# A change to a kernel

A Trainium2 kernel in Tile. Each change is traced through the code before it is run; then its result is given, and at the end why.

## The inputs

From the reference program:

~~~python
kernel_name = 'mk_gnn_resnorm_d2_gnn_r8_10e588'
~~~

The reference program's inputs, by name, type and shape:

~~~text
x: float32 [2500, 256]
src: int32 [82500]
dst: int32 [82500]
edge_type_8: int32 [82500]
edge_weight1: float32 [82500, 1]
L0_gnn_basis: float32 [2, 8, 256, 256]
L0_gnn_coeff: float32 [2, 8, 8]
L0_gnn_bias: float32 [2, 256]
L1_gnn_W_in: float32 [256, 256]
L1_gnn_b_in: float32 [256]
L1_gnn_W_agg: float32 [3, 256, 256]
L1_gnn_W_self: float32 [3, 256, 256]
L1_gnn_b_hid: float32 [3, 256]
L1_gnn_W_out: float32 [256, 256]
L1_gnn_b_out: float32 [256]
~~~

## The kernel

This version passes the check below. Parts that the changes do not touch are left out, as marked.

~~~python
import math
from contextlib import ExitStack
import numpy as np
import concourse.bass as bass
import concourse.tile as tile
from concourse import mybir
from concourse._compat import with_exitstack
F32 = mybir.dt.float32
F16 = mybir.dt.float16
F8 = mybir.dt.float8e4
U8 = mybir.dt.uint8
I32 = mybir.dt.int32
AF = mybir.ActivationFunctionType
OP = mybir.AluOpType
AX = mybir.AxisListType
PSUM = bass.MemoryType.PSUM
DRAM = bass.MemoryType.DRAM
P = 128
N = 2500
E = 82500
D = 256
R = 8
B = 8
EPS = 1e-5
NCH = -(-E // P)
LAST = E - (NCH - 1) * P
NT = -(-N // P)
TRI = [(0, 7), (2, 12), (5, 16)]
QUI = [(0, 7), (2, 12), (5, 16), (9, 20), (12, 25)]
TW, QW = 16, 25
NTRI, NQUI = NCH // 3, NCH // 5
assert NTRI * 3 == NCH and NQUI * 5 == NCH
GT = 8
NG = -(-NTRI // GT)
NKEY = -(-NTRI // 4) * 4
NKEYA = -(-NQUI // 2) * 2
NSL = -(-NCH // 4) * 4
NPAD = N + 28
DB = 512
NDB = -(-N // DB)
SC = 32.0
SW = 256.0
SN = 256.0
MARGIN = 4.8
GA = 15
SA = 6
HA = 10
CA = 4
GAP = 36
LAGA = 34
PARTS = [(0, 6), (6, 12), (12, 16)]
WHOLE, WP = 6.4, 4
BATCH = [(366, 8), (442, 14), (584, 6)]
PICKS = [range(100, 630, 26), [*range(12, 330, 29), *range(345, 600, 42)]]
PICK_ACT = [(), ()]
PSTEP = 1.1
PLEAD = int(NT * PSTEP) + 7
HEAD0 = 90
EARLY_SELF = [(j, o, 448 + 14 * (2 * j + o)) for j in range(3) for o in range(2)] + [(3, 0, 656), (3, 1, 659)]
def rows_of(t):
    return min(P, N - t * P)
def group_tiles():
    mean = E / N
    def dev(e):
        t = e / E
        return MARGIN * math.sqrt((E - N) * t * (1 - t)) + 40
    lo, hi = [], []
    for g in range(NG):
        e0, e1 = g * GT * 3 * P, min((g + 1) * GT * 3 * P, E) - 1
        lo.append(max(0, math.floor((e0 - dev(e0)) / mean) - 1) // P)
        hi.append((min(N, math.ceil((e1 + dev(e1)) / mean) + 2) - 1) // P)
    return lo, hi
TLO, THI = group_tiles()
NB = len(TRI) + len(QUI) + 1
NF = 2 * NT + 2 * NB + 3
def shape_constants():
    g = np.arange(NCH) // (GT * 3)
    crow = np.stack([np.array(TLO)[g] * P, np.array(THI)[g] * P])
    p = np.arange(P)
    ccol = np.concatenate([(p % TW)[:, None], (p[:, None] % 16 == np.arange(16)[None, :])], 1)
    cmax = np.array([b for _, b in TRI] + [b for _, b in QUI] + [P])
    cmin = np.array([a for a, _ in TRI] + [a for a, _ in QUI] + [0])
    return crow.astype(np.float32), ccol.astype(np.float32), np.concatenate([cmin, cmax]).astype(np.float32)
def bcast_rows(ap, n):
    return bass.AP(tensor=ap.tensor, offset=ap.offset, ap=[[0, P], [1, n]])
class Steps:
    def __init__(self):
        self.work = {}
        self.now = -1
    def at(self, step, fn, *args):
        assert step > self.now
        self.work.setdefault(step, []).append((fn, args))
    def soon(self, steps, fn, *args):
        self.work.setdefault(self.now + steps, []).insert(0, (fn, args))
    def run_until(self, step):
        while self.now < step:
            self.now += 1
            for fn, args in self.work.pop(self.now, ()):
                fn(*args)
def layernorm(nc, pool, y, n, eps):
    st = pool.tile([P, nc.vector.BN_STATS_DIM], F32, name="st")
    nc.vector.bn_stats(st[:n], y[:n])
    mv = pool.tile([P, nc.vector.BN_AGGR_DIM], F32, name="mv")
    nc.vector.bn_aggr(mv[:n], st[:n])
    sd = pool.tile([P, 1], F32, name="sd")
    nc.scalar.activation(sd[:n], mv[:n, 1:2], AF.Sqrt, bias=eps[:n])
    nc.vector.reciprocal(sd[:n], sd[:n])
    nc.vector.tensor_scalar(y[:n], y[:n], mv[:n, 0:1], sd[:n], op0=OP.subtract, op1=OP.mult)
def general(ctx, tc, x, srcT, dstT, etT, nrmT, basis, coeff, bias, w_in, b_in, w_agg, w_self, b_hid,
            w_out, b_out, out, x_d, h_d, x1_d):
    nc = tc.nc
    one = ctx.enter_context(tc.tile_pool(name="g_one", bufs=1))
    two = ctx.enter_context(tc.tile_pool(name="g_two", bufs=2))
    ps_s = ctx.enter_context(tc.tile_pool(name="g_ps_s", bufs=1, space=PSUM))
    ps_o = ctx.enter_context(tc.tile_pool(name="g_ps_o", bufs=1, space=PSUM))
    H = NT // 2
    iota = one.tile([P, H * P], F32, name="g_iota")
    nc.gpsimd.iota(iota, pattern=[[1, H * P]], base=0, channel_multiplier=0,
                   allow_small_or_imprecise_dtypes=True)
    iop = one.tile([P, 1], F32, name="g_iop")
    nc.gpsimd.iota(iop, pattern=[[0, 1]], base=0, channel_multiplier=1,
                   allow_small_or_imprecise_dtypes=True)
    ident = one.tile([P, P], F32, name="g_ident")
    nc.vector.tensor_scalar(ident, iota[:, :P], iop, None, op0=OP.is_equal)
    eps = one.tile([P, 1], F32, name="g_eps")
    nc.vector.memset(eps, EPS)
    zero = one.tile([P, 2 * D], F32, name="g_zero")
    nc.vector.memset(zero, 0.0)
    ones = one.tile([P, D], F32, name="g_ones")
    nc.vector.memset(ones, 1.0)
    src = one.tile([P, NCH], I32, name="g_src")
    nc.sync.dma_start(src, srcT)
    rel = one.tile([P, NCH], I32, name="g_rel")
    nc.sync.dma_start(rel, etT)
    dst_i = one.tile([P, NCH], I32, name="g_dsti")
    nc.sync.dma_start(dst_i, dstT)
    nrm = one.tile([P, NCH], F32, name="g_nrm")
    nc.sync.dma_start(nrm, nrmT)
    dst = one.tile([P, NCH], F32, name="g_dst")
    nc.vector.tensor_copy(dst, dst_i)
    srcf = one.tile([P, NCH], F32, name="g_srcf")
    nc.vector.tensor_copy(srcf, src)
    srcr = one.tile([P, NCH], I32, name="g_srcr")
    nc.vector.tensor_scalar(srcr, src, float(R), None, op0=OP.mult)
    nc.vector.tensor_add(rel, srcr, rel)
    W0 = one.tile([P, 2, 2, R, D], F32, name="g_W0")
    cb = one.tile([P, B, 2, R], F32, name="g_cb")
    for b in range(B):
        nc.sync.dma_start(cb[:, b], bcast_rows(coeff[16 * b], 2 * R).rearrange("p (l r) -> p l r", l=2))
    for l in range(2):
        for h in range(2):
            for b in range(B):
                bs = two.tile([P, D], F32, name="g_bs")
                nc.sync.dma_start(bs, basis[l, b, h * P:(h + 1) * P])
                for r in range(R):
# ... lines 156 to 161 left out
    W1 = one.tile([P, len(mats), 2, D], F32, name="g_W1")
# ... lines 163 to 165 left out
    bb = one.tile([P, len(rows), D], F32, name="g_bb")
    for k, m in enumerate(rows):
        nc.sync.dma_start(bb[:, k], bcast_rows(m, D))
    deg = one.tile([P, NT], F32, name="g_deg")
    def transposed(y, n):
        pt = ps_o.tile([P, 2, P], F32, name="g_pt")
        for f in range(2):
            nc.tensor.transpose(pt[:, f, :n], y[:n, f * P:(f + 1) * P], ident[:n, :n])
        yT = two.tile([P, 2, P], F32, name="g_yT")
        nc.vector.tensor_copy(yT[:, :, :n], pt[:, :, :n])
        return yT
    def segment_sum(table, ix, seg, weights, finish):
        for half in range(2):
            acc = ps_s.tile([P, H // 2, 2 * D], F32, name="g_acc")
            for k in range(H // 2):
                nc.tensor.matmul(acc[:, k], zero[:, :P], zero, start=True, stop=False, skip_group_check=True)
            def chunk(c, n):
                m = two.tile([P, 3], F32, name="g_m")
# ... lines 184 to 189 left out
                if table is not None:
                    o = two.tile([P, 1], I32, name="g_o")
                    nc.vector.tensor_copy(o[:n], ix[:n, c])
                    v = two.tile([P, D], F32, name="g_v")
# ... lines 194 to 196 left out
                S = two.tile([P, H, P], F32, name="g_S")
                nc.vector.tensor_scalar(S[:n].rearrange("p a b -> p (a b)"), iota[:n], m[:n, 0:1], m[:n, 1:2],
                                        op0=OP.is_equal, op1=OP.mult)
                for k in range(H):
                    nc.tensor.matmul(acc[:, k // 2, (k % 2) * D:(k % 2 + 1) * D], S[:n, k], v[:n],
                                     start=False, stop=False, skip_group_check=True)
            with tc.For_i(0, NCH - 1, 1) as i:
                chunk(bass.ds(i, 1), P)
# ... lines 205 to 207 left out
    def project(h):
        for t in range(NT):
            n = rows_of(t)
            y = two.tile([P, D], F32, name="g_y")
            nc.sync.dma_start(y[:n], h[t * P:t * P + n])
            yT = transposed(y, n)
            xr = two.tile([P, R, D], F32, name="g_xr")
            for r in range(0, R, 2):
                po = ps_o.tile([P, 2, D], F32, name="g_po")
# ... lines 217 to 221 left out
    def product(ins, n, b):
        po = ps_o.tile([P, D], F32, name="g_pm")
        for k, (yT, m) in enumerate(ins):
            for f in range(2):
                nc.tensor.matmul(po[:n], yT[:, f, :n], W1[:, m, f], start=(k + f == 0),
                                 stop=(k == len(ins) - 1 and f == 1))
        z = two.tile([P, D], F32, name="g_z")
        nc.vector.tensor_add(z[:n], po[:n], bb[:n, b])
        return z
    def end_rel(t, acc):
        n = rows_of(t)
        y = two.tile([P, D], F32, name="g_y")
# ... lines 234 to 238 left out
        xt = two.tile([P, D], F32, name="g_xt")
# ... lines 240 to 248 left out
    def end_degree(t, acc):
        nc.vector.tensor_scalar(deg[:, t:t + 1], acc[:, 0:1], 1.0, None, op0=OP.max)
    segment_sum(None, None, srcf, False, end_degree)
    nc.vector.reciprocal(deg, deg)
    def end_mean(t, acc):
        n = rows_of(t)
        y = two.tile([P, D], F32, name="g_y")
        nc.vector.tensor_scalar(y[:n], acc[:n], deg[:n, t:t + 1], None, op0=OP.mult)
        aT = transposed(y, n)
        xt = two.tile([P, D], F32, name="g_xt")
# ... lines 259 to 266 left out
        xt = two.tile([P, D], F32, name="g_xt")
# ... lines 268 to 271 left out
    for layer in range(3):
        segment_sum(h_d[(layer + 1) % 2], dst_i, srcf, False, end_mean)
@with_exitstack
def gnn_kernel(ctx, tc, x, srcT, dstT, etT, nrmT, dst3, dst5, dst5q, dstk, srcr, crow, ccol, cbnd,
# ... lines 276 to 278 left out
    dram = ctx.enter_context(tc.tile_pool(name="dram", bufs=1, space=DRAM))
    wr_d = dram.tile([2, 2, R, D, D], F16, name="wr_d")
    h1_d = dram.tile([N, D], F32, name="h1_d")
    x1_d = dram.tile([N, D], F32, name="x1_d")
    h2_d = dram.tile([N, D], F32, name="h2_d")
    xr_d = dram.tile([N, R, D], F32, name="xr_d")
    part_d = dram.tile([NDB, 2, P, DB], F32, name="part_d")
    self_d = dram.tile([NDB, 2, P, DB], F32, name="self_d")
    ideg_d = dram.tile([1, N], F32, name="ideg_d")
    xs_d = dram.tile([N, 2 * D], F16, name="xs_d")
    fl = ctx.enter_context(tc.tile_pool(name="fl", bufs=1, side="right"))
    ok = fl.tile([P, NF], F32, name="ok")
    bad = fl.tile([P, 1], I32, name="bad")
# ... lines 292 to 295 left out
    with tc.tile_pool(name="end", bufs=1) as end, tc.tile_pool(name="ps_end", bufs=1, space=PSUM) as ps_end:
        one = end.tile([P, P], F32, name="one")
        nc.vector.memset(one, 1.0)
        s = end.tile([P, 1], F32, name="s")
        nc.vector.reduce_sum(s, ok, axis=AX.X)
        ps = ps_end.tile([P, 1], F32, name="ps")
# ... lines 302 to 308 left out
def fast_path(ctx, tc, x, srcT, dstT, etT, nrmT, dst3, dst5, dst5q, dstk, srcr, crow, ccol, cbnd,
# ... lines 310 to 312 left out
    keep = ctx.enter_context(tc.tile_pool(name="keep", bufs=1, side="right"))
    AT = keep.tile([P, NT, NPAD], F8, name="AT")
    ATu = AT.bitcast(U8)
    ATi = AT.bitcast(I32)
    both = [keep.tile([P, NT, 2, D], F16, name="both%d" % k) for k in range(2)]
    ATz = AT.rearrange("p a b -> p (a b)").bitcast(F32)
    const = ctx.enter_context(tc.tile_pool(name="const", bufs=1))
    l0 = ctx.enter_context(ExitStack())
    edge = l0.enter_context(tc.tile_pool(name="edge", bufs=1))
    idx = edge.tile([P, NCH], I32, name="idx")
    HEAD = 48
    nc.sync.dma_start(idx[:, :HEAD], srcT[:, :HEAD])
    ident = const.tile([P, P], F32, name="ident")
    iota = const.tile([P, P], F32, name="iota")
    nc.gpsimd.iota(iota, pattern=[[1, P]], base=0, channel_multiplier=0,
                   allow_small_or_imprecise_dtypes=True)
    iotah = const.tile([P, P], F16, name="iotah")
    iota4 = const.tile([P, P, 4], F16, name="iota4")
    iop = const.tile([P, 1], F32, name="iop")
    nc.gpsimd.iota(iop, pattern=[[0, 1]], base=0, channel_multiplier=1,
                   allow_small_or_imprecise_dtypes=True)
    nc.scalar.activation(const.tile([P, 1], F32, name="root"), iop, AF.Sqrt)
    nodes = const.tile([P, NT], F32, name="nodes")
    nc.gpsimd.iota(nodes, pattern=[[P, NT]], base=-(N // 2), channel_multiplier=1,
                   allow_small_or_imprecise_dtypes=True)
    minus = const.tile([P, NT], F32, name="minus")
    one_c = const.tile([P, 1], F32, name="one_c")
    ccs = const.tile([P, 17], F32, name="ccs")
    eps = const.tile([P, 1], F32, name="eps")
    ones = const.tile([P, P], F16, name="ones")
    id16 = const.tile([P, P], F16, name="id16")
    sws = const.tile([2, P], F16, name="sws")
    b2 = const.tile([2, 3, D], F16, name="b2")
    gpool = l0.enter_context(tc.tile_pool(name="gpool", bufs=GA + 2))
    cpool = l0.enter_context(tc.tile_pool(name="cpool", bufs=6))
    h4pool = l0.enter_context(tc.tile_pool(name="h4pool", bufs=7))
    apool = l0.enter_context(tc.tile_pool(name="apool", bufs=2))
    rpool = l0.enter_context(tc.tile_pool(name="rpool", bufs=2))
    ps_a = l0.enter_context(tc.tile_pool(name="ps_a", bufs=2, space=PSUM))
    ps_t = l0.enter_context(tc.tile_pool(name="ps_t", bufs=1, space=PSUM))
    ps_acc = l0.enter_context(tc.tile_pool(name="ps_acc", bufs=2, space=PSUM))
    ps_h = l0.enter_context(tc.tile_pool(name="ps_h", bufs=1, space=PSUM))
    hpool = l0.enter_context(tc.tile_pool(name="hpool", bufs=2))
    nrm = edge.tile([P, NCH], F32, name="nrm")
    key = edge.tile([P, 3, NKEY], F16, name="key")
    key32 = edge.tile([P, HEAD0], F32, name="key32")
    bk = edge.tile([P, NG], F32, name="bk")
    W = edge.tile([P, 2, 2, R, D], F16, name="W")
    l01 = ExitStack()
    build = l01.enter_context(tc.tile_pool(name="build", bufs=1))
    spool = l01.enter_context(tc.tile_pool(name="spool", bufs=SA + 5))
    bwork = l01.enter_context(tc.tile_pool(name="bwork", bufs=8))
    ps_b = l01.enter_context(tc.tile_pool(name="ps_b", bufs=2, space=PSUM))
    iota2 = build.tile([P, NT * 13, 2], F16, name="iota2")
    nc.gpsimd.iota(iota2, pattern=[[1, NT * 13], [0, 2]], base=0, channel_multiplier=0,
                   allow_small_or_imprecise_dtypes=True)
    nrml = build.tile([P, NCH], F32, name="nrml")
    sl = build.tile([P, NSL], F16, name="sl")
    keyA = build.tile([P, 5, NKEYA], F16, name="keyA")
    bq = build.tile([1, NQUI], I32, name="bq")
    bmx = build.tile([P, NB], F32, name="bmx")
    bmn = build.tile([P, NB], F32, name="bmn")
    def mode(layer, c):
        if c in picked[layer]:
            return 2
        return layer + 1 if layer or c >= HEAD0 else 0
    assert HEAD0 % 6 == 0 and HEAD0 <= PICKS[0][0]
    gathered, picked = {}, [{c + k for c in PICKS[l] for k in range(2)} for l in range(2)]
    def gather(layer, c, table):
        if c in picked[layer]:
            return
        n = P if c < NCH - 1 else LAST
        g = gpool.tile([P, D], F32, name="g")
        if mode(layer, c) == 1:
            g = g.bitcast(F16)
            table = xs_d
        nc.gpsimd.indirect_dma_start(
            out=g[:n], out_offset=None, in_=table,
            in_offset=bass.IndirectOffsetOnAxis(ap=idx[:n, c:c + 1], axis=0))
        gathered[layer, c] = g
    for c in range(GA):
        gather(0, c, x)
    steps = Steps()
    S1 = NCH + GAP
    prep_ctx = ExitStack()
    prep = prep_ctx.enter_context(tc.tile_pool(name="prep", bufs=1))
    ti = prep.tile([P, NCH], I32, name="ti")
    tj = prep.tile([P, NCH], I32, name="tj")
    tb = prep.tile([P, NCH], I32, name="tb")
    rel3 = prep.tile([P, NCH], F32, name="rel3")
    def keys(c0, c1):
        s = slice(c0, c1)
        nc.sync.dma_start(ti[:, s], dstT[:, s])
        nc.sync.dma_start(tb[:, s], bcast_rows(dst3[c0:c1], c1 - c0))
        nc.sync.dma_start(tj[:, s], etT[:, s])
        nc.sync.dma_start(nrm[:, s], nrmT[:, s])
        if c0:
            nc.sync.dma_start(idx[:, s], srcT[:, s])
    def keys_1(c0, c1):
        s = slice(c0, c1)
        nc.vector.tensor_sub(rel3[:, s], ti[:, s], tb[:, s])
        for j, (a, b) in enumerate(TRI):
            s, k = slice(c0 + j, c1, 3), key[:, j, c0 // 3:c1 // 3]
            nc.vector.tensor_scalar(k, tj[:, s], float(b - a), float(a), op0=OP.mult, op1=OP.subtract)
            nc.vector.tensor_add(k, k, rel3[:, s])
        h = min(c1, HEAD0)
        nc.vector.tensor_copy(key32[:, c0:h].rearrange("p (i j) -> p j i", j=3), key[:, :, c0 // 3:h // 3])
        s = slice(c0, c1)
        nc.vector.tensor_scalar(nrm[:, s], nrm[:, s], SN, None, op0=OP.mult)
    def parts_of_norms():
        hi = tj.bitcast(F16)[:, :NCH]
        nc.vector.tensor_copy(hi, nrm)
        nc.vector.tensor_sub(nrml, nrm, hi)
# ... lines 426 to 436 left out
    cf = prep.tile([P, 2, R], F32, name="cf")
    nc.scalar.dma_start(cf.rearrange("p l r -> p (l r)"), coeff)
    mix = prep.tile([P, 2, R, 16], F32, name="mix")
# ... lines 440 to 442 left out
    def w_load(l, q):
        bs = stage[:, q % 4 * 4 * D:(q % 4 + 1) * 4 * D].bitcast(F32).rearrange("p (k o) -> p k o", k=2)
        nc.sync.dma_start(bs, basis[l].rearrange("b (i k) o -> (b i) k o", k=16)[:, 2 * q:2 * q + 2])
        return bs
    def w_mix(l, q, bs, pool, name):
        wo = stage[:, (16 + q % 2 * 4) * D:(20 + q % 2 * 4) * D].rearrange("p (q k o) -> p q k o", q=2, k=2)
        pw = pool.tile([P, 2, D], F32, name=name)
        nc.tensor.matmul(pw, mix[:, l].rearrange("p r i -> p (r i)"), bs, start=True, stop=True)
        steps.at(steps.now + (1 if l == 0 else 3), lambda: nc.scalar.mul(wo[:, 0], pw, SW))
        def low():
            nc.vector.scalar_tensor_tensor(wo[:, 1], pw, SW, wo[:, 0], op0=OP.mult, op1=OP.subtract)
            nc.sync.dma_start(wr_d[l].rearrange("t r (i k) o -> (r i) t k o", k=16)[:, :, 2 * q:2 * q + 2], wo)
        steps.at(steps.now + (2 if l == 0 else 5), low)
    def load_w(l):
        for t in range(2):
            for h in range(2):
                nc.sync.dma_start(W[:, t, h], wr_d[l, t, :, h * P:(h + 1) * P].rearrange("r p o -> p r o"))
    bss = [w_load(0, q) for q in range(4)]
    keys(HEAD, NCH)
    def w_first(q):
        w_mix(0, q, bss[q], ps_b, "pb")
        if q < 4:
            bss.append(w_load(0, q + 4))
        if q == 7:
            steps.at(steps.now + 3, load_w, 0)
    for q in range(8):
        steps.at(3 + 2 * q, w_first, q)
    tk = prep.tile([P, NG], I32, name="tk")
    br = both[1][0:1, 2:5].rearrange("p t q d -> p (t q d)").bitcast(F32).rearrange("p (k d) -> p k d", k=3)
    bp = both[1][0:1, 5:8].rearrange("p t q d -> p (t q d)").rearrange("p (q k d) -> p q k d", q=2, k=3)
    def biases():
        nc.vector.tensor_scalar(bp[:, 0], br, SC, None, op0=OP.mult)
        nc.vector.scalar_tensor_tensor(bp[:, 1], br, SC, bp[:, 0], op0=OP.mult, op1=OP.subtract)
        for q in range(2):
            nc.sync.dma_start(b2[q:q + 1], bp[:, q])
    def keys_2():
        keys_1(HEAD, NCH)
    def keys_3():
        nc.sync.dma_start(tk, dstk)
        nc.sync.dma_start(tb, bcast_rows(dst5, NCH))
        nc.sync.dma_start(bq, dst5q)
        nc.sync.dma_start(br[:, :2], bias[None])
        nc.sync.dma_start(br[:, 2], b_in[None])
    def keys_4():
        nc.vector.tensor_scalar(tj, idx, 127, None, op0=OP.bitwise_and)
        nc.vector.tensor_copy(sl[:, :NCH], tj)
        nc.vector.tensor_scalar(tj, idx, 7, None, op0=OP.logical_shift_right)
        nc.vector.tensor_sub(rel3, ti, tb)
        for j, (a, b) in enumerate(QUI):
            s, k = slice(j, NCH, 5), keyA[:, j, :NQUI]
            nc.vector.tensor_scalar(k, tj[:, s], float(b - a), float(a), op0=OP.mult, op1=OP.subtract)
            nc.vector.tensor_add(k, k, rel3[:, s])
        nc.vector.tensor_copy(bk, tk)
        nc.vector.tensor_scalar(bk, bk, ccs[:, 0:1], None, op0=OP.add)
    def check_row(row):
        nc.sync.dma_start(tb if row is dst3 else tb.bitcast(F32), bcast_rows(row, NCH))
    def check(k, m, k_max=None, k_min=None):
        for j in range(m):
            v = rel3[:, j:NCH:m]
            if k_max is not False:
                nc.vector.tensor_reduce(bmx[:, k + j:k + j + 1], v, axis=AX.X, op=OP.max)
            if k_min is not False:
                nc.vector.tensor_reduce(bmn[:, k + j:k + j + 1], v, axis=AX.X, op=OP.min)
    def checks(k):
# ... lines 507 to 513 left out
        elif k == 2:
            nc.vector.tensor_sub(rel3, ti, tb.bitcast(F32))
            check(8, 1, k_max=False)
            check_row(crow[1])
        elif k == 3:
            nc.vector.tensor_sub(rel3, ti, tb.bitcast(F32))
            check(8, 1, k_min=False)
            bnd = prep.tile([P, 2 * NB], F32, name="bnd")
            nc.sync.dma_start(bnd, bcast_rows(cbnd, 2 * NB))
            nc.vector.tensor_tensor(ok[:, 2 * NT:2 * NT + NB], bmn, bnd[:, :NB], op=OP.is_ge)
            nc.vector.tensor_tensor(ok[:, 2 * NT + NB:2 * NT + 2 * NB], bmx, bnd[:, NB:], op=OP.is_lt)
    NZ = NT * NPAD // 4
    ZA = 16
    def zero(k):
        n = NZ // ZA
        nc.scalar.memzero(ATz[:, k * n:(k + 1) * n])
# ... lines 530 to 537 left out
    for q in range(8):
        t = 24 * (q // 2 + 4) + 17 + q % 2 * 6
        steps.at(t - 6, lambda q=q: w2.append(w_load(1, q)))
        steps.at(t, lambda q=q: w_mix(1, q, w2[q], ps_t, "pt"))
    for k in range(4):
        steps.at(400 + 8 * k, checks, k)
# ... lines 544 to 548 left out
    def count_hot(c):
        if c % 4 == 0:
            ohs_[c // 4] = ohs = bwork.tile([P, P, 4], F16, name="ohs", bufs=3)
            nc.vector.tensor_tensor(ohs, iota4, sl[:, None, c:c + 4].to_broadcast([P, P, 4]), op=OP.is_equal)
        q, j = divmod(c, 5)
        if q % 2 == 0:
            a, b = QUI[j]
            w = NT * (b - a)
            ohd_[q // 2, j] = ohd = bwork.tile([P, NT * 13, 2], F16, name="ohd")
            nc.vector.tensor_tensor(ohd[:, :w], iota2[:, :w], keyA[:, None, j, q:q + 2].to_broadcast([P, w, 2]),
                                    op=OP.is_equal)
    def count_mm(c):
        n = P if c < NCH - 1 else LAST
        q, j = divmod(c, 5)
        a, b = QUI[j]
        if j == 0:
            pbs[q] = ps_b.tile([P, NT, QW], F32, name="pb")
        nc.tensor.matmul(pbs[q][:, :, a:b], ohs_[c // 4][:n, :, c % 4],
                         ohd_[q // 2, j][:n, :NT * (b - a), q % 2].rearrange("p (s d) -> p s d", s=NT),
                         start=(j == 0), stop=(j == 4), skip_group_check=True)
    def count_add(q):
        v = nc.vector.value_load(bq[0:1, q:q + 1], min_val=0, max_val=N)
        s = ATu[:, :, bass.ds(v, QW)]
        nc.vector.tensor_add(s, s, pbs.pop(q))
    def count_at(c):
        late = c - (NCH - LAGA - 2)
        return c + LAGA if late < 0 else NCH + 20 + late // 2
# ... lines 576 to 582 left out
    def split_x(t):
        n = rows_of(t)
        xs = build.tile([P, D], F32, name="xs", bufs=4)
        nc.sync.dma_start(xs[:n], x[t * P:t * P + n])
        steps.at(steps.now + 3, lambda: nc.scalar.mul(both[0][:n, t, 0], xs[:n], SC))
        def low():
            nc.vector.scalar_tensor_tensor(both[0][:n, t, 1], xs[:n], SC, both[0][:n, t, 0],
                                           op0=OP.mult, op1=OP.subtract)
            nc.sync.dma_start(xs_d[t * P:t * P + n], both[0][:n, t].rearrange("p q d -> p (q d)"))
        steps.at(steps.now + 4, low)
    for t in range(NT):
        steps.at(20 + 2 * t, split_x, t)
    def weighted(layer, c, rows):
        n = P if c < NCH - 1 else LAST
        gathered[layer, c] = g = cpool.tile([P, 2 * D], F16, name="cv")
        nc.scalar.mul(g[:n, :D], rows[:n], nrm[:n, c:c + 1])
        steps.at(steps.now + 1, lambda: nc.vector.scalar_tensor_tensor(
            g[:n, D:], rows[:n], nrm[:n, c:c + 1], g[:n, :D], op0=OP.mult, op1=OP.subtract))
    def pick(layer, c, s):
        st = {}
        def load():
            st["i"] = hpool.tile([P, 2 * P], I32, name="si", bufs=1)
            nc.sync.dma_start(st["i"], bcast_rows(srcr[c * P:(c + 2) * P], 2 * P))
        def shift():
            st["s"] = hpool.tile([P, 2 * P], F16, name="ss")
            nc.vector.tensor_scalar(st["s"], st["i"], float(-(N // 2)), None, op0=OP.add)
        def hot(t):
            n = rows_of(t)
            st[t] = oh = hpool.tile([P, 2 * P], F16, name="oh", bufs=8)
            if t in PICK_ACT[layer]:
                nc.scalar.activation(oh[:n], st["s"][:n], AF.Abs, bias=minus[:n, t:t + 1])
                nc.scalar.activation(oh[:n], oh[:n], AF.Relu, bias=one_c[:n], scale=-1.0 / SN)
            else:
                nc.vector.tensor_scalar(oh[:n], st["s"][:n], nodes[:n, t:t + 1], 1.0 / SN,
                                        op0=OP.is_equal, op1=OP.mult)
        def mm(t):
            n = rows_of(t)
            if t == 0:
                st["p"] = ps_h.tile([P, 2, D], F32, name="ph")
            oh = st.pop(t)
            for k in range(2):
                for q in range(2):
                    nc.tensor.matmul(st["p"][:, k], oh[:n, k * P:(k + 1) * P], both[layer][:n, t, q],
                                     start=(t == k == q == 0), stop=(t == NT - 1 and q == 1), skip_group_check=True)
        def out():
            for k in range(2):
                weighted(layer, c + k, st["p"][:, k])
# ... lines 630 to 632 left out
        for t in range(NT):
            steps.at(s + int(PSTEP * t), hot, t)
            steps.at(s + int(PSTEP * t) + 3, mm, t)
        steps.at(s + PLEAD - 3, out)
    for c in PICKS[0]:
        pick(0, c, c)
    for c in PICKS[1]:
        pick(1, c, S1 + c)
    tiles_of, first_group, last_group = [], {}, {}
# ... lines 642 to 646 left out
    def l0_layer(layer, s0, table, finalize):
        acc, agg, H_, S_, psA_ = {}, {}, {}, {}, {}
        def hot(i, j):
            w = R * (TRI[j][1] - TRI[j][0])
            H_[i, j] = H = h4pool.tile([P, R * 11, 4], F16, name="H")
            nc.vector.tensor_tensor(H[:, :w], iota4[:, :w], key[:, None, j, 4 * i:4 * i + 4].to_broadcast([P, w, 4]),
                                    op=OP.is_equal)
        def weigh(c):
# ... lines 655 to 657 left out
            if m == 0:
                S_[c] = S = spool.tile([P, R * 11], F32, name="S")
# ... lines 660 to 663 left out
            H = H_[k // 4, j][:n, :w, k % 4]
# ... lines 665 to 667 left out
            S = spool.tile([P, R * 11], F32, name="S").bitcast(F16).rearrange("p (q k) -> p q k", q=2)
# ... lines 669 to 674 left out
        def convert(c):
            weighted(layer, c, gathered[layer, c])
        def scatter(c):
# ... lines 678 to 681 left out
            if k % GT == 0 and j == 0:
                agg[g] = apool.tile([P, 2, 2 * R, P], F16, name="agg")
            if bt == 0 and j == 0:
                psA_[bank] = ps_a.tile([P, 2 * R, 2 * TW], F32, name="psA")
            G, S = gathered.pop((layer, c)), S_.pop(c)
            if mode(layer, c) == 0:
                pairs = [(G[:n], S[0])]
            else:
                G = [G[:n, :D], G[:n, D:]]
# ... lines 691 to 697 left out
            if j == 2 and (bt == 1 or k == NTRI - 1):
# ... lines 699 to 701 left out
                scale = 1.0 if layer else 1.0 / SN if c >= HEAD0 else SC / SN
                steps.soon(2, lambda: nc.scalar.mul(hi, ps, scale))
                steps.at(steps.now + 4, lambda: nc.vector.scalar_tensor_tensor(
                    lo, ps, scale, hi, op0=OP.mult, op1=OP.subtract))
        def transform(g, part, m, st):
            if part == 0:
                st["pt"] = ps_t.tile([P, D], F32, name="pt")
            for i in range(part * 2, part * 2 + 2):
                for q, t in ((0, 0), (0, 1), (1, 0)):
                    nc.tensor.matmul(st["pt"][:m], agg[g][:, q, i, :m], W[:, t, i // R, i % R],
                                     start=(i == 0 and q == t), stop=(i == 2 * R - 1 and q == 1))
            if part == 7:
                agg.pop(g)
        def select(g, m, st):
            for t in tiles_of[g]:
                st[t] = sel = rpool.tile([P, P], F16, name="sel", bufs=3)
                nc.vector.tensor_scalar(sel[:m], iotah[:m], bk[:m, g:g + 1], -float(P * t),
                                        op0=OP.subtract, op1=OP.is_equal)
        def rows(g, m, st):
            st["rows"] = r = rpool.tile([P, 2, D], F16, name="rows")
            nc.scalar.mul(r[:m, 0], st["pt"][:m], 1.0 / SW)
            steps.at(steps.now + 1, lambda: nc.vector.scalar_tensor_tensor(
                r[:m, 1], st["pt"][:m], 1.0 / SW, r[:m, 0], op0=OP.mult, op1=OP.subtract))
        def begin(g):
            for t in tiles_of[g]:
                if g == first_group[t]:
                    acc[t] = ps_acc.tile([P, D], F32, name="acc")
                    nc.tensor.matmul(acc[t], ones[:2], b2[:, layer], start=True, stop=False)
        def spread(g, m, st):
            for t in tiles_of[g]:
                for q in range(2):
                    nc.tensor.matmul(acc[t], st[t][:m], st["rows"][:m, q], start=False,
                                     stop=(g == last_group[t] and q == 1))
        for c in range(NCH):
# ... lines 736 to 762 left out
        def start():
            for j in range(3):
                hot(0, j)
            for c in range(SA):
                weigh(c)
        return start, end
    def finish_1(s, t, acc):
        n = rows_of(t)
        def a():
            h = rpool.tile([P, D], F32, name="rows")
            if t % 2 or t < NT - 2:
                nc.scalar.activation(h[:n], acc.pop(t)[:n], AF.Relu, scale=1.0 / SN)
            else:
                nc.vector.tensor_scalar(h[:n], acc.pop(t)[:n], 0.0, 1.0 / SN, op0=OP.max, op1=OP.mult)
            nc.sync.dma_start(h1_d[t * P:t * P + n], h[:n])
            steps.at(steps.now + 1, lambda: nc.scalar.mul(both[1][:n, t, 0], h[:n], SN))
            steps.at(steps.now + 2, lambda: nc.vector.scalar_tensor_tensor(
                both[1][:n, t, 1], h[:n], SN, both[1][:n, t, 0], op0=OP.mult, op1=OP.subtract))
        steps.at(s, a)
# ... lines 782 to 787 left out
    bh = const.tile([P, 3, 2], F32, name="bh")
    hT = both[0].rearrange("p t q d -> p (t q d)").rearrange("p (q f n) -> p q f n", q=2, f=2)
    Wm = both[1].rearrange("p t q d -> p (t q d)")[:, :6 * 4 * D].rearrange("p (m q f d) -> p m q f d", m=6, q=2, f=2)
    def weights(k):
        return Wm[:, k - 1] if k else env["W0"]
    matrices = (w_self[0], w_agg[0], w_self[1], w_agg[1], w_self[2], w_agg[2], w_out)
    l02 = ExitStack()
    env = {}
    def open_2():
        l01.close()
        hp = ctx.enter_context(tc.tile_pool(name="hp", bufs=1, side="right"))
        hl[0] = hp.tile([P, NT, 2, D], F16, name="hl0")
        env["W0"] = hp.tile([P, 2, 2, D], F16, name="W0")
        env["one"] = l02.enter_context(tc.tile_pool(name="l02a", bufs=1))
        env["work"] = l02.enter_context(tc.tile_pool(name="work", bufs=2))
        env["ps_m"] = l02.enter_context(tc.tile_pool(name="ps_m", bufs=1, space=PSUM))
        env["ps_p"] = l02.enter_context(tc.tile_pool(name="ps_p", bufs=1, space=PSUM))
        env["Win"] = env["one"].tile([P, 2, 2, D], F16, name="Win")
        split_w(w_in, env["Win"])
        env["bo"] = bo_bc = env["one"].tile([P, D], F32, name="bo_bc")
        nc.sync.dma_start(bo_bc, bcast_rows(b_out, D))
    def layernorm(pool, y, n, okc, low):
        st = pool.tile([P, nc.vector.BN_STATS_DIM], F32, name="st")
        nc.vector.bn_stats(st[:n], y[:n])
        mv = pool.tile([P, nc.vector.BN_AGGR_DIM], F32, name="mv")
        nc.vector.bn_aggr(mv[:n], st[:n])
        sd = pool.tile([P, 1], F32, name="sd")
        nc.vector.tensor_scalar(ok[:n, okc:okc + 1], mv[:n, 1:2], 2.0 ** -10 if low else 1e30, None,
                                op0=OP.is_gt if low else OP.is_lt)
        def root():
            nc.scalar.activation(sd[:n], mv[:n, 1:2], AF.Sqrt, bias=eps[:n])
        def rest():
            nc.vector.reciprocal(sd[:n], sd[:n])
            nc.vector.tensor_scalar(y[:n], y[:n], mv[:n, 0:1], sd[:n], op0=OP.subtract, op1=OP.mult)
        return root, rest
    def finish_2(s, t, acc):
        n = rows_of(t)
        d0 = t * P
        st = {}
        def fetch():
            st["x"] = xt = env["work"].tile([P, D], F32, name="xt")
            nc.sync.dma_start(xt[:n], x[d0:d0 + n])
        def a():
            work = env["work"]
            st["y"] = y = work.tile([P, D], F32, name="y")
            nc.vector.scalar_tensor_tensor(y[:n], acc.pop(t)[:n], 1.0 / SC, st["x"][:n], op0=OP.mult, op1=OP.add)
            st["ln"] = layernorm(work, y, n, t, True)
        def a2():
            st["ln"][0]()
        def b():
            st["ln"][1]()
        def c():
            st["pT"] = pT = env["ps_m"].tile([P, 2, P], F32, name="pm")
            for f in range(2):
                nc.tensor.transpose(pT[:, f, :n], st["y"][:n, f * P:(f + 1) * P], ident[:n, :n])
        def d():
            st["xT"] = xT = env["work"].tile([P, 2, 2, P], F16, name="xT")
            nc.scalar.mul(xT[:, 0, :, :n], st["pT"][:, :, :n], SC)
        def d2():
            nc.vector.scalar_tensor_tensor(st["xT"][:, 1, :, :n], st["pT"][:, :, :n], SC, st["xT"][:, 0, :, :n],
                                           op0=OP.mult, op1=OP.subtract)
        def e():
            st["ph"] = ph = env["ps_m"].tile([P, D], F32, name="pm")
            nc.tensor.matmul(ph[:n], sws[:, :n], b2[:, 2], start=True, stop=False)
            for f in range(2):
                for q, t in ((0, 0), (0, 1), (1, 0)):
                    nc.tensor.matmul(ph[:n], st["xT"][:, q, f, :n], env["Win"][:, t, f], start=False,
                                     stop=(f == 1 and q == 1))
        def f():
            nc.scalar.mul(hl[0][:n, t, 0], st["ph"][:n], 1.0 / SW)
        def g():
            nc.vector.scalar_tensor_tensor(hl[0][:n, t, 1], st["ph"][:n], 1.0 / SW, hl[0][:n, t, 0],
                                           op0=OP.mult, op1=OP.subtract)
        def turn():
            st["px"] = px = env["ps_m"].tile([P, 2, 2, P], F16, name="pm")
            for q in range(2):
                for f in range(2):
                    nc.tensor.transpose(px[:, q, f, :n], hl[0][:n, t, q, f * P:(f + 1) * P], id16[:n, :n])
        def turned():
            nc.scalar.copy(hT[:, :, :, d0:d0 + n], st["px"][:, :, :, :n])
        def end():
            nc.vector.tensor_add(st["y"][:n], st["y"][:n], env["bo"][:n])
            nc.sync.dma_start(x1_d[d0:d0 + n], st["y"][:n])
        for (t0, t1), (start, _) in zip(PARTS, BATCH):
            assert not t0 <= t < t1 or s + 13 < S1 + start, (t, s + 13 - S1)
        steps.at(s - 3, fetch)
        for k, fn in zip((0, 2, 3, 6, 7, 8, 9, 11, 12, 13, 14, 15), (a, a2, b, c, d, d2, e, f, g, end, turn, turned)):
            steps.at(s + k, fn)
        for j, _, start in EARLY_SELF:
            assert t // 4 != j or s + 15 < S1 + start, (t, s + 15 - S1)
        return s + 15
    def flip(i, j0):
        js = range(j0, min(j0 + 2, NT))
        ni, nj = rows_of(i), min(2 * P, N - j0 * P)
        px = env["ps_p"].tile([P, 2, 2, P], F32, name="pp")
        for k, j in enumerate(js):
            n = rows_of(j)
            nc.tensor.matmul(px[:n, 0, k, :ni], AT[:ni, i, j * P:j * P + n], id16[:ni, :ni], start=True, stop=True)
            if j != i:
                nc.tensor.matmul(px[:ni, 1, k, :n], AT[:n, j, i * P:i * P + ni], id16[:n, :n], start=True, stop=True)
        steps.soon(1, flipped, i, j0, px)
    def flipped(i, j0, px):
        ni, nj = rows_of(i), min(2 * P, N - j0 * P)
        full = nj // P
        if full:
            nc.scalar.copy(AT[:, j0:j0 + full, i * P:i * P + ni], px[:, 0, :full, :ni], saturate=False)
        if nj % P:
            n = nj % P
            nc.scalar.copy(AT[:n, j0 + full, i * P:i * P + ni], px[:n, 0, full, :ni], saturate=False)
        o = P if i == j0 else 0
        if nj > o:
            nc.scalar.copy(AT[:ni, i, j0 * P + o:j0 * P + nj],
                           px[:ni, 1].rearrange("p k n -> p (k n)")[:, o:nj], saturate=False)
    def whole(i, k):
        n = NPAD // WP
        u = ATi[:, i, k * n // 4:(k + 1) * n // 4]
        if i == k == 0:
            env["bits"] = env["one"].tile([P, n // 4], I32, name="bits")
            env["deg"] = env["one"].tile([P, NT, WP], F32, name="deg")
            nc.vector.tensor_copy(env["bits"], u)
        else:
            nc.vector.tensor_tensor(env["bits"], env["bits"], u, op=OP.bitwise_or)
        nc.scalar.activation(AT[:, i, k * n:(k + 1) * n], ATu[:, i, k * n:(k + 1) * n], AF.Copy,
                             accum_out=env["deg"][:, i, k:k + 1], saturate=False)
    def degrees():
        bits, one = env["bits"], env["one"]
        mn, mx = [one.tile([P, 1], F32, name=n) for n in ("mn", "mx")]
        dg = one.tile([P, NT], F32, name="dg")
        def store():
            full = N // P
            with nc.allow_non_contiguous_dma(reason="one number per node"):
                nc.sync.dma_start(ideg_d[0, :full * P].rearrange("(t p) -> p t", p=P), dg[:, :full])
                nc.sync.dma_start(ideg_d[0, full * P:].rearrange("(t p) -> p t", t=1), dg[:N % P, full:])
        for k, fn in enumerate((
                lambda: nc.vector.tensor_scalar(bits, bits, 0xF0F0F0F0 - (1 << 32), None, op0=OP.bitwise_and),
                lambda: nc.vector.tensor_scalar(bits, bits, 0, None, op0=OP.is_equal),
                lambda: nc.vector.tensor_reduce(mn, bits, axis=AX.X, op=OP.min),
                lambda: nc.vector.tensor_copy(ok[:, NF - 1:], mn),
                lambda: nc.vector.reduce_sum(dg, env["deg"], axis=AX.X),
                lambda: nc.vector.reduce_sum(ok[:, NF - 2:NF - 1], dg, axis=AX.X),
                lambda: nc.vector.tensor_scalar(dg, dg, 1.0, None, op0=OP.max),
                lambda: nc.vector.tensor_reduce(mx, dg, axis=AX.X, op=OP.max),
                lambda: nc.vector.tensor_scalar(ok[:, NF - 3:NF - 2], mx, 2048.0, None, op0=OP.is_lt),
                lambda: nc.vector.reciprocal(dg, dg), store)):
            steps.at(steps.now + 2 + k, fn)
    def early(b, u):
        j, h = divmod(u, 2)
        d0, w = j * DB, min(DB, N - j * DB)
        t0, t1 = PARTS[b]
        st = {}
        def mm(ts, first, last):
            if first:
                st["p"] = env["ps_p"].tile([P, DB], F32, name="pp")
                if b:
                    st["old"] = env["work"].tile([P, DB], F32, name="old")
                    nc.sync.dma_start(st["old"][:, :w], part_d[j, h, :, :w])
            for t in ts:
                for q in range(2):
                    nc.tensor.matmul(st["p"][:, :w], hl[0][:, t, q, h * P:(h + 1) * P], AT[:, t, d0:d0 + w],
                                     start=(t == t0 and q == 0), stop=(t == t1 - 1 and q == 1))
        def fin():
            new = st["old"] if b else env["work"].tile([P, DB], F32, name="old")
            if b:
                nc.vector.tensor_add(new[:, :w], st["p"][:, :w], new[:, :w])
            else:
                nc.vector.tensor_copy(new[:, :w], st["p"][:, :w])
            nc.sync.dma_start(part_d[j, h, :, :w], new[:, :w])
        s, gap = BATCH[b]
        s += S1 + u * gap
        half = (t0 + t1) // 2
        steps.at(s, mm, range(t0, half), True, False)
        steps.at(s + 1, mm, range(half, t1), False, True)
        steps.at(s + 3, fin)
    def weigh_part(pw, w, mat, mov, o, first, last):
        k = 0
        for f in range(2):
            for a, b in ((0, 0), (0, 1), (1, 0)):
                nc.tensor.matmul(pw[:, :w], mat[:, a, f, o * P:(o + 1) * P], mov[:, b, f],
                                 start=(first and k == 0), stop=(last and k == 5))
                k += 1
    def early_self(j, o):
        pw = env["ps_p"].tile([P, DB], F32, name="pp")
        weigh_part(pw, DB, weights(0), hT[:, :, :, j * DB:(j + 1) * DB], o, True, True)
        def out():
            sf = env["work"].tile([P, DB], F32, name="old")
            nc.vector.tensor_copy(sf, pw)
            nc.sync.dma_start(self_d[j, o], sf)
        steps.at(steps.now + 2, out)
    for j, o, start in EARLY_SELF:
        steps.at(S1 + start, early_self, j, o)
    steps.at(count_at(NCH - 1) + 9, open_2)
    def split_w(m, dst):
        wt = env["work"].tile([P, 2 * D], F32, name="old").rearrange("p (h o) -> p h o", h=2)
        nc.sync.dma_start(wt, m.rearrange("(h p) o -> p h o", p=P))
        steps.at(steps.now + 4, lambda: nc.scalar.mul(dst[:, 0], wt, SW))
        steps.at(steps.now + 6, lambda: nc.vector.scalar_tensor_tensor(
            dst[:, 1], wt, SW, dst[:, 0], op0=OP.mult, op1=OP.subtract))
    def scale_bias():
        with nc.allow_non_contiguous_dma(reason="bias vectors by partition"):
            nc.sync.dma_start(bh, b_hid.rearrange("l (h p) -> p l h", p=P))
        nc.vector.tensor_scalar(bh, bh, SC, None, op0=OP.mult)
    steps.at(S1 + 42, scale_bias)
    steps.at(S1 + 430, lambda: split_w(matrices[0], weights(0)))
    assert PICKS[1][-1] < 612
    steps.at(S1 + 612, split_w, matrices[1], weights(1))
    s = S1 + 16
    for i in range(NT):
        for k in range(WP):
            steps.at(s + int(WHOLE * (i + k / WP)), whole, i, k)
    s += int(WHOLE * NT)
    steps.at(s, degrees)
    for i in range(NT):
        for j0 in range(i, NT, 2):
            steps.at(s, flip, i, j0)
            s += 2
    assert s <= S1 + BATCH[0][0]
    for b in range(len(PARTS)):
        for u in range(2 * NDB):
            early(b, u)
    load_w(1)
    for c in range(GA):
        gather(1, c, h1_d)
    start, end2 = l0_layer(1, S1, h1_d, finish_2)
    start()
    steps.run_until(max(end2, max(steps.work)))
    l02.close()
    l0.close()
    lp = ctx.enter_context(tc.tile_pool(name="lp", bufs=1))
    lw = ctx.enter_context(tc.tile_pool(name="lw", bufs=2))
    ps_g = ctx.enter_context(tc.tile_pool(name="ps_g", bufs=2, space=PSUM))
    ps_w = ctx.enter_context(tc.tile_pool(name="ps_w", bufs=2, space=PSUM))
    ps_x = ctx.enter_context(tc.tile_pool(name="ps_x", bufs=2, space=PSUM))
    hl[1] = lp.tile([P, NT, 2, D], F16, name="hl1")
    def split_rest(k):
        dst = weights(k)
        wt = lw.tile([P, 2 * D], F32, name="tmp", bufs=5).rearrange("p (h o) -> p h o", h=2)
        nc.sync.dma_start(wt, matrices[k].rearrange("(h p) o -> p h o", p=P))
        nc.scalar.mul(dst[:, 0], wt, SW)
        nc.vector.scalar_tensor_tensor(dst[:, 1], wt, SW, dst[:, 0], op0=OP.mult, op1=OP.subtract)
    class Block:
        def __init__(self, l, d0, w):
            self.l, self.d0, self.w = l, d0, w
            self.first = PARTS[-1][1] if l == 0 else 0
            self.tiles = range(d0 // P, -(-(d0 + w) // P))
        def fetch(self):
            w, d0 = self.w, self.d0
            self.idg = lw.tile([P, DB], F32, name="idg")
            nc.sync.dma_start(self.idg[:, :w], bcast_rows(ideg_d[0, d0:d0 + w], w))
            self.old = []
            if self.l == 0:
                for h in range(2):
                    old = lw.tile([P, DB], F32, name="tmp", bufs=5)
                    nc.sync.dma_start(old[:, :w], part_d[d0 // DB, h, :, :w])
                    self.old.append(old)
            self.selfs = []
            if self.l == 0 and w == DB:
                for o in range(2):
                    sf = lw.tile([P, DB], F32, name="sf", bufs=4)
                    nc.sync.dma_start(sf, self_d[d0 // DB, o])
                    self.selfs.append(sf)
            self.x1 = {}
        def fetch_x1(self):
            if self.l == 2:
                for t in self.tiles:
                    n = rows_of(t)
                    self.x1[t] = xr = lw.tile([P, DB], F32, name="tmp", bufs=5)[:, :D]
                    nc.sync.dma_start(xr[:n], x1_d[t * P:t * P + n])
        def aggregate(self, ss):
            if ss[0] == self.first:
                self.pg = ps_g.tile([P, 2, DB], F32, name="pg")
            for s in ss:
                k = rows_of(s)
                for h in range(2):
                    for q in range(2):
                        nc.tensor.matmul(self.pg[:, h, :self.w], hl[self.l % 2][:k, s, q, h * P:(h + 1) * P],
                                         AT[:k, s, self.d0:self.d0 + self.w],
                                         start=(s == self.first and q == 0), stop=(s == NT - 1 and q == 1))
        def mean(self):
            w = self.w
            self.agh = lw.tile([P, 2, 2, DB], F16, name="agh")
            ags = []
            for h in range(2):
                ags.append(lw.tile([P, DB], F32, name="ag"))
                ag = ags[h][:, :w]
                if self.old:
                    nc.vector.tensor_add(ag, self.pg[:, h, :w], self.old[h][:, :w])
                    nc.vector.tensor_mul(ag, ag, self.idg[:, :w])
                else:
                    nc.vector.tensor_mul(ag, self.pg[:, h, :w], self.idg[:, :w])
                nc.scalar.copy(self.agh[:, 0, h, :w], ag)
            for h in range(2):
                nc.vector.tensor_sub(self.agh[:, 1, h, :w], ags[h][:, :w], self.agh[:, 0, h, :w])
        def weigh(self, o):
            l, w, s = self.l, self.w, slice(self.d0, self.d0 + self.w)
            pw = ps_w.tile([P, DB], F32, name="pw")
            early = bool(self.selfs)
            if not early:
                weigh_part(pw, w, weights(2 * l), hT[:, :, :, s], o, True, False)
            weigh_part(pw, w, weights(2 * l + 1), self.agh[:, :, :, :w], o, early, True)
            h32 = lw.tile([P, DB], F32, name="h32")
            if early:
                nc.vector.tensor_add(h32, pw, self.selfs[o])
            nc.scalar.activation(h32[:, :w], (h32 if early else pw)[:, :w], AF.Relu, bias=bh[:, l, o:o + 1],
                                 scale=1.0 / SW)
            self.h32 = getattr(self, "h32", []) + [h32]
        def store_h(self):
            w, s = self.w, slice(self.d0, self.d0 + self.w)
            for o in range(2):
                nc.scalar.copy(hT[:, 0, o, s], self.h32[o][:, :w])
                nc.vector.tensor_sub(hT[:, 1, o, s], self.h32[o][:, :w], hT[:, 0, o, s])
        def turn(self, t):
            n = rows_of(t)
            if self.l < 2:
                px = ps_x.tile([P, 2, 2, P], F16, name="px")
# ... lines 1102 to 1107 left out
            px = ps_x.tile([P, D], F32, name="px")
# ... lines 1109 to 1115 left out
            nc.vector.scalar_tensor_tensor(xr[:n], px[:n], 1.0 / (SC * SW), xr[:n], op0=OP.mult, op1=OP.add)
            for fn in layernorm(lw, xr, n, NT + t, False):
                fn()
            nc.sync.dma_start(out[t * P:t * P + n], xr[:n])
# ... lines 1120 to 1122 left out
    def weigh_0(bl):
        bl.fetch_x1()
        bl.weigh(0)
    def weigh_1(bl):
        bl.weigh(1)
        bl.store_h()
    def follow(bl):
        return [lambda: weigh_0(bl), lambda: weigh_1(bl)] + [lambda t=t: bl.turn(t) for t in bl.tiles]
    first = blocks[:NDB]
    for j, bl in enumerate(first):
# ... lines 1133 to 1143 left out
    after = {14: [2, 2, 1, 1, 1, 1, 2, 2, 2, 0], 6: [0, 1, 1, 0, 1, 1, 1, 1, 0, 0]}
# ... lines 1145 to 1161 left out
_INS = ['L0_gnn_basis', 'L0_gnn_coeff', 'L0_gnn_bias', 'L1_gnn_W_in', 'L1_gnn_b_in', 'L1_gnn_W_agg',
        'L1_gnn_W_self', 'L1_gnn_b_hid', 'L1_gnn_W_out', 'L1_gnn_b_out']
def kernel(**inputs):
# ... lines 1165 to 1167 left out
    from concourse.bass_utils import run_bass_kernel_spmd as _run
    nc = _bacc.Bacc("TRN2", target_bir_lowering=False, num_devices=1)
    arrays, args = {}, []
    def give(name, a):
        a = np.ascontiguousarray(a)
        arrays[f"in_{name}_dram"] = a
        args.append(nc.dram_tensor(f"in_{name}_dram", a.shape, _mybir.dt.from_np(a.dtype), kind="ExternalInput").ap())
    def columns(name, fill):
        a = np.asarray(inputs[name]).reshape(E)
        if fill:
            a = np.concatenate([a, np.repeat(a[-1:], NCH * P - E)])
        else:
            a = np.pad(a, (0, NCH * P - E))
        return a.reshape(NCH, P)
    give("x", inputs["x"])
    dst = columns("dst", True)
    give("src", columns("src", False).T)
    give("dst", dst.T)
    give("edge_type_8", columns("edge_type_8", False).T)
    give("edge_weight1", columns("edge_weight1", False).T)
    first = dst[:, 0]
    give("dst3", np.repeat(first[::3], 3))
    give("dst5", np.repeat(first[::5], 5))
    give("dst5q", first[::5][None])
    src_rows = columns("src", False).reshape(-1)
    tri = np.concatenate([first[::3], np.repeat(first[-1:], NG * GT - NTRI)])
    give("dstk", np.repeat(tri.reshape(NG, GT), TW, axis=1).T)
# ... lines 1195 to 1202 left out
    o = nc.dram_tensor("out_0_dram", (N, D), F32, kind="ExternalOutput").ap()
# ... lines 1204 to 1208 left out
~~~

## The check

Each version is built for the chip and then run in the instruction-level simulator with its race detector on. The run must end, and the outputs must be finite and agree with the reference within bounds. A version can fail by a data race, a semaphore race, a deadlock, NaN or inf, wrong values, a read of memory that it has not written, or a refusal by the build. The simulator fills memory that was never written with NaN and refuses most reads of bytes that still belong to an earlier tile. Tile gives a tile its slot at its first write; tiles of one tag take their slots in the order in which the code first writes them, while other ready work may be reordered; a deadlock over slots is found when the kernel is built.

## Change 1, to the kernel above

~~~diff
--- before.py
+++ after.py
@@ -49,9 +49,9 @@
 GAP = 36
 LAGA = 34
 PARTS = [(0, 6), (6, 12), (12, 16)]
-WHOLE, WP = 6.4, 4
+WHOLE, WP = 6.2, 4
 BATCH = [(366, 8), (442, 14), (584, 6)]
-PICKS = [range(100, 630, 26), [*range(12, 330, 29), *range(345, 600, 42)]]
+PICKS = [range(100, 630, 26), [*range(12, 330, 26), *range(345, 600, 42)]]
 PICK_ACT = [(), ()]
 PSTEP = 1.1
 PLEAD = int(NT * PSTEP) + 7
@@ -907,8 +907,9 @@
             nc.vector.tensor_copy(env["bits"], u)
         else:
             nc.vector.tensor_tensor(env["bits"], env["bits"], u, op=OP.bitwise_or)
-        nc.scalar.activation(AT[:, i, k * n:(k + 1) * n], ATu[:, i, k * n:(k + 1) * n], AF.Copy,
-                             accum_out=env["deg"][:, i, k:k + 1], saturate=False)
+        steps.at(steps.now + 3, lambda: nc.scalar.activation(
+            AT[:, i, k * n:(k + 1) * n], ATu[:, i, k * n:(k + 1) * n], AF.Copy,
+            accum_out=env["deg"][:, i, k:k + 1], saturate=False))
     def degrees():
         bits, one = env["bits"], env["one"]
         mn, mx = [one.tile([P, 1], F32, name=n) for n in ("mn", "mx")]
@@ -994,7 +995,7 @@
     for i in range(NT):
         for k in range(WP):
             steps.at(s + int(WHOLE * (i + k / WP)), whole, i, k)
-    s += int(WHOLE * NT)
+    s += int(WHOLE * NT) + 3
     steps.at(s, degrees)
     for i in range(NT):
         for j0 in range(i, NT, 2):
~~~

### Trace

1. The diff by hunk.
- `WHOLE` goes from 6.4 to 6.2: steps of `whole` over `AT`, `env["bits"]`, `env["deg"]`.
- The first range of `PICKS[1]` steps by 26, not 29: tags `si`, `ss`, `oh`, `ph`, `cv`, and the set `picked[1]`.
- In `whole`, the ACT Copy over `AT` is put off three steps by a lambda.
- `s += int(WHOLE * NT) + 3` moves `degrees` and every `flip`.

2. Sizes: E = 82500 gives NCH = 645; NT = 20; S1 = 645 + 36 = 681. 1.1 × 20 = 22, so PLEAD = 29.

3. `whole` trips. The base is S1+16. (0,0) falls at offset 0, (10,0) at 62, (19,3) at int(6.2 × 19.75) = 122. The ACT copies follow at 3, 65 and 125. `steps.now + 3` always exceeds `now`, so the assertion in `at` holds. Does the lambda capture a loop variable late? `i`, `k` and `n` are locals of one `whole` call, so each closure has its own.

4. Can the OR read bytes already converted? For one (i,k), DVE reads `ATi[:, i, k*158:(k+1)*158]`, which is bytes k*632 to (k+1)*632, the range ACT later overwrites. The read is now three steps ahead in code. It is a write after a read on two engines over the same tile, which Tile orders; ranges for different (i,k) are disjoint.

5. Is `env["deg"]` complete before it is read? `degrees` starts at offset 124 + 3 = 127; even a rounding down to 126 stays past 125. Its `reduce_sum(dg, env["deg"])` is entry 4, thus 127 + 2 + 4 = 133. All 80 columns are written by 125. The `deg` tile is created at offset 0 and first written at 3, in its own slot.

6. Could `flip` see raw counts instead of F8? The first flip is at 127, two steps after the last copy at 125. Flips number 10+10+9+9+…+1+1 = 110, two steps each: 143 + 220 = 363 relative to S1. `assert s <= S1+BATCH[0][0]` needs at most 366, so it holds. The last `flipped` is at 362, and `early` reads `AT` from 366.

7. Does `whole` still begin after the counting? `count_at(644)`: late = 35, giving 645+20+17 = 682; `open_2` is at 691 and `whole` begins at 697, as before.

8. New picks: 12, 38, …, 324 (13 entries), then 345, 387, …, 597. `assert PICKS[1][-1] < 612` holds, and `srcr[c*P:(c+2)*P]` ends at 599 chunks, inside 645. No pair overlaps another. The filtering in `gather` follows `picked`, rebuilt from the same list; the load and shift lines of `pick` are left out.

9. Spacing for `ph`, one buffer in `ps_h`. From a pick's base: `hot` at 0 to 20, `mm` at 3 to 23, `out` at 26, the low half at 27. At spacing 26 the next `mm(0)` is at 29, after 27. The join 324 to 345 is only 21: the second pick's `mm(0)` is at 24, ahead of `out` at 26 and 27. Does the new first write overwrite or deadlock?

10. Overwriting: the new `ph` gets its slot only after the old tile's release, and that release depends on all accessors, the `scalar.mul` and `scalar_tensor_tensor` in `weighted` included. The old sums therefore survive.

11. Deadlock: the old readers need the matmuls up to offset 23, earlier in code, and a `cv` slot of six. A `cv` slot frees through scatter matmuls. Those scatters do not read `ph` of 345, and ready work may pass the blocked `mm(0)`. No earlier `cv` depends on `ph` of 345 either, since its own `out` is at 47.

12. `oh`, eight buffers: the last `hot` of 324 is at 20, the first of 345 at 21, so tag order keeps the two picks apart. The ninth `hot` of 345 (t=8, offset 21+8 = 29) needs `mm(0)` released, but it comes after the readers at 26 and 27 even on DVE. `ss` has two slots; only these two picks overlap. The wait graph has no loop in the printed lines.

13. Bank flags: `start` is set only at t=k=q=0. The Trainium skill's PSUM page says that clears the bits of the whole bank, so k=1 overwrites at t=0 and accumulates later. The release in step 10 keeps the two picks' groups from being open together.

14. Weighing: the delayed copy meets all its consumers, and the assertions hold. The riskiest access is `mm(0)` of pick 345 on the single `ph` slot, closed by slot release after `out` of 324 plus reordering of ready scatters. The remaining risk is a slot deadlock there; the forecast is a pass.

Verdict before the run: it passes the check (chance of passing: 85 in 100).

### Result

The version deadlocked.

~~~text
DeadlockException: Deadlock detected!
Tile ph_23644 (needed by I-23645, InstMatmult from kernel.py::625) is waiting for a slot of tag 'ph' (without tag= or offset=, a tile's tag is its name) of pool 'ps_h' (bufs=1); all of that tag's slots are held by ph_23136.
Tile g_23897 (needed by I-23900, InstDMACopy from kernel.py::389) is waiting for a slot of tag 'g' (without tag= or offset=, a tile's tag is its name) of pool 'gpool' (bufs=17); all of that tag's slots are held by g_23446, g_23469, g_23497, g_23517, g_23549, g_23569, g_23594, g_23621, g_23656, g_23690, g_23719, g_23742, g_23770, g_23797, g_23827, g_23846, g_23873.
If the tiles on a line above must be live at the same time, raise bufs= for their tag or give some of them another tag.
  line 1205, in kernel: with _tile.TileContext(nc) as tc:
~~~

## Trying a fix

Step 9 found the place: the message's first wait is the new `ph` of pick 345, with `ph_23136` of pick 324 holding the slot. `mm(0)` comes at 24, before `out` at 26 and 27; waiting `g_23897` likely follows. At least 26 steps between picks are needed; starting at 350 supplies them.

~~~diff
--- before.py
+++ after.py
@@ -52,5 +52,5 @@
 WHOLE, WP = 6.2, 4
 BATCH = [(366, 8), (442, 14), (584, 6)]
-PICKS = [range(100, 630, 26), [*range(12, 330, 26), *range(345, 600, 42)]]
+PICKS = [range(100, 630, 26), [*range(12, 330, 26), *range(350, 600, 41)]]
 PICK_ACT = [(), ()]
 PSTEP = 1.1
~~~

The join 324 to 350 is now 26, so the new `mm(0)` at 29 follows the old readers at 26 and 27, as in layer 0's picks. The second range still has seven picks, 350 to 596, below 612, and 13 plus 7 remain in all. New risk: moved picks meet the omitted scatter schedule at other residues. It looks small. Chance of passing: 86 in 100.

The patched version passed the check.

The passing run bears out moving the second range to start at 350: the join becomes 26 steps with all 20 picks and the delayed Copy kept. "At least 26 steps between picks are needed" is false: for `ph`, 25 suffice by code order, placing `mm(0)` at 28 after the reader at 27. The patch cures the fault and gives up the old second-range starts. It was not run on a chip; no run tested the change's other hunks alone.

## Why change 1 failed

A tile's first write waits until its tag has a free slot, and a slot is freed only after all accessors of the old tile. With `bufs=1`, the readers must therefore be able to finish without work held behind that write. The wait and the `bufs=1` come from the message and the pool's declaration. Before the change the first range ended at 302, leaving a gap of 43. Which work held the readers back is not in the message.

On a chip. The build stops while the instructions are being ordered, so no program exists and nothing reaches a chip.

The trace in hindsight. Step 9 found the place and the right numbers. Step 11 then closed it with "ready work may pass the blocked `mm(0)`". That other work may be reordered does not promise that all work the readers need will be. It was not checked which PE instructions, issued after `mm(0)`, must finish before `weighted` gets its turn.

The printed code showed enough for alarm: one `ph` buffer, with its next first write three steps before its last reader. Everywhere else in the printed lists the gap is 26 or more, so the readers come first; the patched version has that at the join too, and it passed.

Step 12's "The wait graph has no loop in the printed lines" fell with it; it also left out `gpool`, which the message's second wait names. Step 14 rests on the same reordering as step 11, so its forecast of a pass fell too. Step 10 is right that the old sums survive, but that answers overwriting, not progress. The arithmetic on `whole` and `flip` in steps 3 to 7 recounts correctly, and the message names none of their tiles.

To carry over. When the step of a pick list changes, recompute the gap where its ranges join. With a tag of one buffer, the plain way is to put the next tile's first write in code after the last reader of the previous tile. An earlier first write needs proof that those readers depend on nothing held behind it.
